# A change to a kernel

A Trainium2 kernel in raw Bass. Each change is traced through the code before it is run; then its result is given, and at the end why.

## The inputs

From the reference program:

~~~python
kernel_name = 'mk_seq_postln_d1_jaxref_r4_ed1e14'
~~~

The reference program's inputs, by name, type and shape:

~~~text
L0_attn_x: float32 [8, 512, 256]
L0_attn_Wqkv: float32 [256, 768]
L0_attn_Wout: float32 [256, 256]
L0_ffn_w1_w: float32 [1024, 256]
L0_ffn_w1_s: float32 [1024]
L0_ffn_w2_w: float32 [1024, 256]
L0_ffn_w2_s: float32 [1024]
L0_ffn_h1_w: float32 [1024, 1024]
L0_ffn_h1_s: float32 [1024]
L0_ffn_h2_w: float32 [1024, 1024]
L0_ffn_h2_s: float32 [1024]
L0_ffn_w3_w: float32 [256, 1024]
L0_ffn_w3_s: float32 [256]
~~~

## The kernel

This version passes the check below. Parts that the changes do not touch are left out, as marked.

~~~python
from contextlib import ExitStack
import numpy as np
import concourse.bass as bass
from concourse import mybir
ALU = mybir.AluOpType
ACT = mybir.ActivationFunctionType
AX = mybir.AxisListType
F32 = mybir.dt.float32
F32R = mybir.dt.float32r
U8 = mybir.dt.uint8
P = 128
NB = 8
TB = 512
NT = TB // P
D = 256
KD = D // P
H = 16
HD = D // H
HALF = HD // 2
# ... lines 20 to 24 left out
GH = 4
NG = H // GH
STEPS = NG * NT
SLOT = 64
PARTS = 3 * HD
H8 = H // 2
# ... lines 31 to 49 left out
LAG_NORM, LAG_TURN, LAG_WEIGH = 2, 3, 4
# ... lines 51 to 75 left out
OPENS = (0, 2, 3, 5)
# ... lines 77 to 95 left out
def gelu_order():
    order = {}
    for K in range(-4, TILES * PAIRS):
        p, kappa = divmod(K, TILES)
        for name, kk in raw_gelus(kappa):
            pair = p + 1 if kappa >= 24 else p
            if pair < PAIRS:
                order[pair, name, kk] = len(order)
    return order
GELU_NO = gelu_order()
def att_block(T, step):
    b, r = divmod(T - step, STEPS)
    return b if r == 0 and 0 <= b < NB else None
def split_block(T):
    b = att_block(T, SPLIT_X)
    return 2 if T == SPLIT_2 else b if b is not None and b > 2 else None
def proj_block(T, step):
    if att_block(T + 1, step) == NB - 1:
# ... lines 114 to 119 stand in the diff
    uses = []
    for kind, steps in (("A", QK_A), ("B", QK_B), ("V", V_STEP), ("P", PROJ_STEP), ("N", TURN_STEP)):
        for n, step in enumerate(steps):
            b = (proj_block if kind == "P" else att_block)(T, step)
            if b is not None and (b > 0 or step >= 0) and ((kind, n) in EARLY and (kind, b) != ("P", NB - 1)) == early:
                uses.append((kind, b, n))
    return uses
def misc_order():
    order = []
    for T in range(FFN_AT + 16 * NB):
        order += misc_uses(T, True) + misc_uses(T, False)
    return order
MISC = misc_order()
MISC_NO = {use: n for n, use in enumerate(MISC)}
def glu_unit(m, up):
    return 4 * (m // 2) + 2 * up + m % 2
def unit_of(idx):
    if idx < GLU_UNITS:
        return ("U" if idx % 4 >= 2 else "G"), 2 * (idx // 4) + idx % 2
    return "H", idx - GLU_UNITS
def slot_units(j):
    return 4 * (j + 1) if j < 4 else GLU_UNITS + j - 3
def wait_count(eng, sem, count):
    if count > 0:
        eng.wait_ge(sem, count)
def build(nc, x, xT, wqkv, wout, wffn, wh2, w3, s1, s2, sh1, sh2, s3, cos, sin, lower, upper, bias, ident, out):
    x_v = x.rearrange("(b t p) d -> b p t d", b=NB, t=NT)
    out_v = out.rearrange("(b t p) d -> b p t d", b=NB, t=NT)
    with ExitStack() as ctx:
# ... lines 149 to 153 left out
        x1_d = scratch("x1_d", (NB, P, NT, D))
# ... lines 155 to 159 left out
        def sb(name, shape, dt=F32, at=None):
            size = int(np.prod(shape[1:])) * (1 if dt == U8 else 4)
            if at is None:
                at = cursor[0]
                cursor[0] += (size + 31) // 32 * 32
            return nc.alloc_sbuf_tensor_at(name, shape, dt, offset=at)
        def bank(name):
            return ctx.enter_context(nc.psum_tensor(name, [P, 512], F32))
        def sem(name):
            return ctx.enter_context(nc.semaphore(name))
# ... lines 170 to 203 left out
        v_s = [sb(f"v_s{i}", [P, NT, H, HD, 2]) for i in range(2)]
        merged_s = [sb(f"merged_s{i}", [P, GH, P]) for i in range(2)]
        prob = [sb(f"prob{i}", [P, GH, P]) for i in range(NPROB)]
        probT = [sb(f"probT{j}", [P, GH, 2 * P]) for j in range(NT)]
        low = [sb(f"low{i}", [P, GH]) for i in range(2)]
        total = [sb(f"total{i}", [P, GH]) for i in range(2)]
        inv = [sb(f"inv{i}", [P, GH]) for i in range(2)]
        head_hi = [sb(f"head_hi{i}", [P, TB], F32R) for i in range(2)]
        head_lo = [sb(f"head_lo{i}", [P, TB], F32R) for i in range(2)]
        attT_hi, attT_lo = sb("attT_hi", [P, KD, TB], F32R), sb("attT_lo", [P, KD, TB], F32R)
        wo_hi, wo_lo = sb("wo_hi", [P, KD, D], F32R), sb("wo_lo", [P, KD, D], F32R)
        x_s = sb("x_s", [P, NT, D])
        bias_s = sb("bias_s", [P, P])
        take_s, lower_s, upper_s = (sb(n, [P, P], U8) for n in ("take_s", "lower_s", "upper_s"))
        a_end = cursor[0]
        assert a_end <= nc.sbuf_usable_end, a_end
        cursor[0] = zone_h0
        wq_f = sb("wq_f", [P, KD, 3 * D])
        wo_f = sb("wo_f", [P, KD, D])
# ... lines 223 to 228 stand in the diff
        cursor[0] = zone_q
        op_hi, op_lo = [], []
        def operand_slot(i):
            op_hi.append(sb(f"op_hi{i}", [P, QK, TB], F32R))
            op_lo.append(sb(f"op_lo{i}", [P, QK, TB], F32R))
        for i in range(2):
            operand_slot(i)
        wc_hi_lo, wc_raw = [], []
        for i in range(NW):
            wc_raw.append(sb(f"wc_raw{i}", [P, TB], at=cursor[0] + 4 * TB))
            wc_hi_lo.append(sb(f"wc{i}", [P, 2, TB], F32R))
        w3_hi = sb("w3_hi", [P, KH, D], F32R)
        w3_raw = sb("w3_raw", [P, KH, D], at=cursor[0])
        w3_lo = sb("w3_lo", [P, KH, D], F32R)
        r0, r1, r2, r3, r4 = (sb(f"r{i}", [P, QK, TB]) for i in range(5))
        raw_of = {"B11": r0, "B21": r1, "B12": r2, "B22": r3}
# ... lines 245 to 252 left out
        x1_s = sb("x1_s", [P, NT, D])
        y_s = sb("y_s", [P, NT, D])
# ... lines 255 to 257 left out
        ps_ffn = banks[0:3]
        ps_score = banks[3:5]
        ps_probT, ps_head, ps_misc = banks[5], banks[6], banks[7]
        ps_first = {("A", 0): banks[0], ("B", 0): banks[1], ("A", 1): banks[2], ("B", 1): banks[6],
                    ("V", 0): banks[7], ("V", 1): banks[5]}
        ps_tile = (banks[7], banks[0], banks[1], banks[2])
        ps_y = (banks[3:5], banks[5:7])
        ps_half = (ps_tile[QK - 1], ps_y[0][0])
        N_CONST = 9
        const_in, const_set, zero_set = sem("const_in"), sem("const_set"), sem("zero_set")
        turns_in, x0_in, x0_hi, x0_split = sem("turns_in"), [sem("x00_in"), sem("x01_in")], sem("x0_hi"), sem("x0_split")
        wattn_in = [sem("wq0_in"), sem("wq1_in"), sem("wo_in")]
        wattn_hi, wattn_split = sem("wattn_hi"), sem("wattn_split")
        xT_in, xT_hi_ready, xT_ready = sem("xT_in"), sem("xT_hi_ready"), sem("xT_ready")
        x_in = sem("x_in")
        first_done, misc_done = sem("first_done"), sem("misc_done")
        rope_read, rope_sum, qk_high, qk_low = sem("rope_read"), sem("rope_sum"), sem("qk_high"), sem("qk_low")
# ... lines 275 to 280 stand in the diff
        inv_ready, prob_ready = sem("inv_ready"), sem("prob_ready")
        head_hi_ready, att_in = sem("head_hi_ready"), [sem("att_in0"), sem("att_in1")]
        res_read = sem("res_read")
        stats_ready, mean_ready, rstd_step, rstd_ready = (
            sem("stats_ready"), sem("mean_ready"), sem("rstd_step"), sem("rstd_ready"))
        x1_ready, x1_out = sem("x1_ready"), sem("x1_out")
        bx_hi_ready, bx_ready = sem("bx_hi_ready"), sem("bx_ready")
        w_in = [sem(f"w_in{i}") for i in range(NRING)]
        w_hi_ready, w_split = sem("w_hi_ready"), sem("w_split")
        w_out = [sem(f"w_out{i}") for i in range(NRING)]
        ffn_done, tanh_ready, silu_ready, gate_ready = (
            sem("ffn_done"), sem("tanh_ready"), sem("silu_ready"), sem("gate_ready"))
        h0_hi_ready, h0_split, h1_ready = sem("h0_hi_ready"), sem("h0_split"), sem("h1_ready")
        h1_out = [sem("h1_out0"), sem("h1_out1")]
        wa_in, s_step, s_out = [sem(f"wa_in{m}") for m in range(QK)], sem("s_step"), sem("s_out")
        wc_in, wc_out = [sem(f"wc_in{i}") for i in range(NW)], [sem(f"wc_out{i}") for i in range(NW)]
        wc_hi, wc_split = sem("wc_hi"), sem("wc_split")
# ... lines 298 to 316 left out
        def move_whole(eng, g, r):
            for j in range(2):
                at, lo = HALF * (GH * g + r + 2 * j), SLOT * r
                for qk in range(2):
                    eng.dma_start(qk_s[g][lo:lo + HD, qk, j].bitcast(F32),
# ... lines 322 to 330 left out
        def _(sp):
# ... lines 332 to 357 left out
            def load_qk(b, hg):
                g, hf = 4 * b + hg, hg // 2
                sp.wait_ge(qk_out, QK_STORES * halves_made(b, hf))
                wait_count(sp, score_done, 8 * (g - 2))
                for qk in range(2):
                    for r in range(2):
                        h0 = qk * H8 + 4 * (hg % 2) + r
# ... lines 365 to 378 left out
            def move_heads(b, hg):
                g = NG * b + hg
# ... lines 381 to 383 left out
                rows = slice(64 * (hg % 2), 64 * (hg % 2) + 64)
                for dst, src in ((attT_hi, head_hi), (attT_lo, head_lo)):
                    sp.dma_start(dst[rows, hg // 2, :].bitcast(F32),
# ... lines 387 to 415 left out
            def load_raws(K):
                p, kappa = divmod(K, TILES)
# ... lines 418 to 421 left out
            def load_w(c):
                p, t = divmod(c, TILES)
                o, m = divmod(t, QK)
# ... lines 425 to 461 left out
            for T in range(STEP_END):
# ... lines 463 to 475 left out
                for hg in range(NG):
                    b = att_block(T, HEAD_STEP[hg])
                    if b is not None:
                        move_heads(b, hg)
                if T == 2:
                    load_qk(0, 2)
                for hg in range(NG):
                    b = att_block(T, QK_LOAD[hg])
                    if b is not None and (b > 0 or hg == 3):
                        load_qk(b, hg)
# ... lines 486 to 503 left out
                if T == W3_STEP:
                    sp.wait_ge(head_done, STEPS * NB)
# ... lines 506 to 530 left out
            for G in range(TILES * PAIRS):
                p, t = divmod(G, TILES)
# ... lines 533 to 548 left out
        def _(pe):
            def passes(w_h, w_l, a_h, a_l):
                return (w_h, a_h), (w_h, a_l), (w_l, a_h)
            def project_qk(acc, hf, second, kc):
                at = 2 * P * hf + P * second
                for n, (w, a) in enumerate(passes(wq_hi[:, kc, at:at + P], wq_lo[:, kc, at:at + P],
                                                  xT_hi[:, kc, :], xT_lo[:, kc, :])):
                    mm = pe.matmul(acc[:, :], w, a, start=(kc == 0 and n == 0), stop=(kc == KD - 1 and n == 2))
                return mm
            def project_v(acc, pair, kc):
                for u in range(2):
                    t = slice((2 * pair + u) * P, (2 * pair + u + 1) * P)
                    for n, (w, a) in enumerate(passes(wq_hi[:, kc, 2 * D:3 * D], wq_lo[:, kc, 2 * D:3 * D],
                                                      xT_hi[:, kc, t], xT_lo[:, kc, t])):
                        mm = pe.matmul(acc[:, u * D:(u + 1) * D], a, w, start=(kc == 0 and u == 0 and n == 0),
                                       stop=(kc == KD - 1 and n == 2), skip_group_check=True)
                return mm
            def project_out(acc, pair):
                for u in range(2):
                    t = slice((2 * pair + u) * P, (2 * pair + u + 1) * P)
                    for kc in range(KD):
                        for n, (w, a) in enumerate(passes(wo_hi[:, kc, :], wo_lo[:, kc, :],
                                                          attT_hi[:, kc, t], attT_lo[:, kc, t])):
                            mm = pe.matmul(acc[:, u * D:(u + 1) * D], a, w,
                                           start=(u == 0 and kc == 0 and n == 0),
                                           stop=(kc == KD - 1 and n == 2), skip_group_check=True)
                return mm
            def misc_free(no):
                if no == 0:
                    pe.wait_ge(v_ready, 2)
# ... lines 579 to 582 left out
                elif kind == "V":
                    pe.wait_ge(v_ready, 2 * b + n + 1)
# ... lines 585 to 588 left out
            def misc(kind, b, n):
# ... lines 590 to 593 left out
                if kind in "AB":
                    pe.wait_ge(xT_ready, b)
                    for kc in range(KD):
                        mm = project_qk(ps_misc, n, kind == "B", kc)
                elif kind == "V":
                    pe.wait_ge(xT_ready, b)
                    for kc in range(KD):
                        mm = project_v(ps_misc, n, kc)
                elif kind == "P":
                    for i in range(2):
                        pe.wait_ge(att_in[i], 32 * KD * (b + 1))
                    if acc is ps_score[0]:
                        pe.wait_ge(merged, 2 * STEPS * NB)
                    mm = project_out(acc, n)
                else:
                    pe.wait_ge(x1_ready, 2 * b + 2)
                    for t in range(NT):
                        mm = pe.transpose(acc[:, t * P:(t + 1) * P], x_s[:, t, n * P:(n + 1) * P], ident_s[:, :])
                mm.then_inc(misc_done, 1)
            def scores(T):
                b, s = divmod(T, STEPS)
                g, i = T // NT, s % NT
                src = qk_s[g % NQK]
                if i == 0:
                    pe.wait_ge(qk_in[g % NQK], qk_count(g))
                k0 = max(i - 1, 0) * P
                for j in range(2):
                    for r in range(2):
                        if j == 0:
                            wait_count(pe, merged, 2 * (T - 1) + r + 1)
                        lo = SLOT * r
                        rows = slice(lo, lo + (HD if g < WHOLE else PARTS))
                        q, k = src[rows, 0, j, i * P:(i + 1) * P], src[rows, 1, j, k0:k0 + 2 * P]
                        if g < WHOLE:
                            q, k = q.bitcast(F32), k.bitcast(F32)
                        mm = pe.matmul(ps_score[r][:, j * 2 * P:(j + 1) * 2 * P], q, k, start=True, stop=True)
                        if j == 1:
                            mm.then_inc(score_done, 1)
            def prob_transpose(T):
                pe.wait_ge(prob_ready, T + 1)
                if T == 0:
# ... lines 635 to 640 stand in the diff
            def weigh(b, hg, j):
                if j == 0:
                    pe.wait_ge(v_ready, 2 * b + 2)
                    if b == 0 and hg == 0:
                        pe.wait_ge(rope_read, 4)
# ... lines 646 to 651 stand in the diff
                                   probT[j][:, c, 0:n], start=(j == 0), stop=(j == NT - 1),
                                   skip_group_check=True)
                mm.then_inc(head_done, 1)
            def weigh_behind(T):
                b, s = divmod(T, STEPS)
                i = s % NT
                if T + LAG_WEIGH < FFN_AT:
                    tiles = ((), (0,), (1,), (2, 3))[i]
                else:
# ... lines 661 to 666 stand in the diff
                if idx < 3 and b == 0:
                    pe.wait_ge(rope_read, 4)
                    return
                if idx < 3:
                    pe.wait_ge(h1_ready, KH * (b - 1) + 5 + idx + 1)
                    return
                kind, m = unit_of(idx - 3)
                read = {"G": silu_ready, "U": gate_ready, "H": h1_ready}[kind]
                pe.wait_ge(read, KH * b + m + 1)
            def ring_ready(b, j):
                if b == 0:
                    pe.wait_ge(w_split, j + 1)
                else:
                    pe.wait_ge(w_in[j % NRING], w_count(b, j))
            def piece(b, q):
                if q < GLU_UNITS:
                    idx, part, j = q, 0, q // 4
                else:
                    h, part = H_FIRST[q - GLU_UNITS] if q < GLU_UNITS + 8 else divmod(q - GLU_UNITS, 4)
# ... lines 686 to 693 left out
                for u in range(2):
# ... lines 695 to 705 left out
                    for n, (w, a) in enumerate(passes(hi[:, at:at + P], lo[:, at:at + P], a_h, a_l)):
                        mm = pe.matmul(acc[:, :], w, a, start=(first and n == 0), stop=(last and n == 2))
                if q < GLU_UNITS or part == 3:
                    mm.then_inc(ffn_done, 1)
# ... lines 710 to 712 left out
            zeros = probT[NT - 1][:].rearrange("p c n -> p (c n)")
            pe.wait_ge(zero_set, 1)
            warm(ps_ffn[2], zeros[:, 0:P], zeros[:, 4 * P:8 * P], 3)
            pe.wait_ge(x0_split, 1)
            pe.wait_ge(wattn_split, 1)
            for hf, second, kind in ((0, 0, "A"), (0, 1, "B"), (1, 0, "A")):
                project_qk(ps_first[kind, hf], hf, second, 0)
            pe.wait_ge(x0_split, 2)
            pe.wait_ge(wattn_split, 2)
            for second, kind in enumerate("AB"):
                project_qk(ps_first[kind, 0], 0, second, 1).then_inc(first_done, 1)
            project_qk(ps_first["A", 1], 1, 0, 1).then_inc(first_done, 1)
            for kc in range(KD):
                mm = project_qk(ps_first["B", 1], 1, 1, kc)
            mm.then_inc(first_done, 1)
            pe.wait_ge(wattn_split, 3)
            for pair in range(2):
                for kc in range(KD):
# ... lines 731 to 737 stand in the diff
                scores(T)
                uses = misc_uses(T, True) + misc_uses(T, False)
                last = [use for use in uses if (use[0], use[2]) in RAMP_LAST]
                for use in uses:
                    if use not in last:
                        misc(*use)
                if not uses or T == FFN_AT - 1:
                    warm(ps_ffn[2], wq_hi[:, 0, 0:P], wq_hi[:, 1, 0:TB],
                         WARM_WHOLE if T < WHOLE * NT else WARM_STEP)
                if T >= LAG_TURN:
                    prob_transpose(T - LAG_TURN)
                if T >= LAG_WEIGH:
                    weigh_behind(T - LAG_WEIGH)
                for use in last:
                    misc(*use)
            for T in range(FFN_AT):
                attention_step(T)
            for T in range(FFN_AT, STEP_END):
                if T < STEPS * NB:
                    scores(T)
                b, f = divmod(T - FFN_AT, STEPS)
                if T < STEPS * NB + LAG_WEIGH:
                    weigh_behind(T - LAG_WEIGH)
                if T < STEPS * NB + LAG_TURN:
                    prob_transpose(T - LAG_TURN)
# ... lines 763 to 775 left out
            def third(U):
                p, u = divmod(U, ROWS)
                b, m = 2 * p + (u >= KH), u if u < KH else (QK + u - KH if u < KH + QK else u - KH - QK)
                pe.wait_ge(h2_split, U + 1)
                for t in range(NT):
# ... lines 781 to 785 left out
                    for n, (w, a) in enumerate(passes(w3_hi[:, m, :], w3_lo[:, m, :],
                                                      h2_hi[U % NH2][:, tok], h2_lo[U % NH2][:, tok])):
                        mm = pe.matmul(ps_y[b % 2][t // 2][:, (t % 2) * D:(t % 2 + 1) * D], a, w,
                                       start=(u % KH == 0 and t % 2 == 0 and n == 0),
                                       stop=(u % KH == KH - 1 and n == 2), skip_group_check=True)
                    if u % KH == KH - 1 and t % 2 == 1:
                        mm.then_inc(y_done, 1)
# ... lines 793 to 809 left out
            def halved_tile(G):
                p, t = divmod(G, TILES)
# ... lines 812 to 817 left out
                for half in range(2):
                    tok = HALVES[half]
                    for kk in range(QK):
                        at = slice(kk * P, (kk + 1) * P)
                        for n, (wt, a) in enumerate(passes(w[:, 0, at], w[:, 1, at],
                                                           op_hi[(PRODUCTS * p + o) % NOP][:, kk, tok],
                                                           op_lo[(PRODUCTS * p + o) % NOP][:, kk, tok])):
                            mm = pe.matmul(ps_half[half][:, tok], wt, a, start=(o == 5 and kk == 0 and n == 0),
                                           stop=(kk == QK - 1 and n == 2), skip_group_check=True)
                    if o == 6 and half == 0:
                        mm.then_inc(h2_mm, 1)
                        third(ROWS * PAIRS - 4)
                        third(ROWS * PAIRS - 3)
                mm.then_inc(h2_mm, 1)
            def tile(G):
                p, t = divmod(G, TILES)
                o, m = divmod(t, QK)
# ... lines 835 to 841 left out
                for kk in range(QK):
# ... lines 843 to 845 left out
                    for n, (wt, a) in enumerate(passes(w[:, 0, at], w[:, 1, at],
                                                       op_hi[O % NOP][:, kk, :], op_lo[O % NOP][:, kk, :])):
                        mm = pe.matmul(ps_tile[m][:, :], wt, a, start=(o in OPENS and kk == 0 and n == 0),
                                       stop=(kk == QK - 1 and n == 2), skip_group_check=True)
                mm.then_inc(h2_mm, 1)
            pe.wait_ge(head_read, NG * NB)
            pe.wait_ge(mask_done, STEPS * NB)
            pe.wait_ge(merged, 2 * STEPS * NB)
# ... lines 854 to 866 left out
        def _(act):
            def stage_v(b, pair, src):
                wait_count(act, head_done, STEPS * (b - 1))
                dst = v_s[b % 2][:, 2 * pair:2 * pair + 2].rearrange("p t h d x -> p (t h d) x")
                act.activation(dst[:, :, 0], src[:, :], ACT.Copy).then_inc(v_ready, 1)
            def qk_top(b, hf):
                act.wait_ge(rope_sum, rotated(b, hf))
                wait_count(act, qk_out, QK_STORES * (halves_made(b, hf) - 1))
                dst = half1_hi if b == 0 else qk_hi
                act.activation(dst[:], rope_p[:], ACT.Copy).then_inc(qk_high, 1)
            def copy_scores(T):
                for r in range(2):
                    act.wait_ge(score_done, 2 * T + r + 1)
                    wait_count(act, exp_done, T - 1)
                    act.activation(merged_s[T % 2][:, r::2, :],
                                   ps_score[r][:, :].rearrange("p (h n) -> p h n", h=2)[:, :, P:2 * P],
                                   ACT.Copy).then_inc(copied, 1)
            def exponentials(T):
                act.wait_ge(low_ready, T + 1)
                wait_count(act, probT_done, T - NPROB + 1)
                wait_count(act, inv_ready, T - 1)
                for c in range(GH):
                    a = act.activation(prob[T % NPROB][:, c, :], merged_s[T % 2][:, c, :], ACT.Exp,
# ... lines 890 to 895 stand in the diff
                wait_count(act, att_in[g % 2], 32 * (g // 2))
                act.activation(head_hi[g % 2][:, :], ps_head[:, :], ACT.Copy).then_inc(head_hi_ready, 1)
            def bx_top(b, kc):
                act.wait_ge(misc_done, MISC_NO["N", b, kc] + 1)
                wait_count(act, ffn_done, UNITS * (b - 1) + GLU_UNITS)
                act.activation(bx_hi[:, kc, :], misc_bank("N", b, kc)[:, :], ACT.Copy).then_inc(bx_hi_ready, 1)
            def gate_tanh(b, m):
                act.wait_ge(ffn_done, UNITS * b + glu_unit(m, 0) + 1)
                wait_count(act, gate_ready, KH * b + m - 1)
                act.activation(silu_s[m % 2][:], ps_ffn[glu_unit(m, 0) % 3][:, :], ACT.Tanh,
                               scale=s1_half[:, m:m + 1]).then_inc(tanh_ready, 1)
            def h0_top(b, m):
# ... lines 908 to 913 stand in the diff
                act.activation(h0_hi[:, m, :], h0_s[m % 2][:], ACT.Copy).then_inc(h0_hi_ready, 1)
            def h1_copy(b, m):
                idx = GLU_UNITS + m
                act.wait_ge(ffn_done, UNITS * b + idx + 1)
                if m < 2:
                    act.wait_ge(h0_split, KH * (b + 1))
                else:
                    act.wait_ge(h1_out[m % 2], 16 * (KH // 2 * b + m // 2))
                act.activation(h1_s[m % 2][:], ps_ffn[idx % 3][:, :], ACT.Copy).then_inc(h1_ready, 1)
            def weight_top(j):
                act.wait_ge(w_in[j % NRING], w_count(0, j))
                act.activation(ring_hi[j % NRING][:], ring_raw[j % NRING][:], ACT.Copy).then_inc(w_hi_ready, 1)
            def raw_gelu(pair, name, kk):
                raw = raw_of[name][:, kk, :]
                act.wait_ge(raw_in[name, kk], 16 * (pair + 1))
                act.activation(raw, raw, ACT.Gelu,
                               scale=sh1_s[:, kk + QK * (name[1] == "2"):kk + QK * (name[1] == "2") + 1]
                               ).then_inc(gelu_ready, 1)
            def raw_gelus_of(K):
                p, kappa = divmod(K, TILES)
# ... lines 934 to 937 left out
            def operand_top(K):
                p, kappa = divmod(K, TILES)
                o, kk = divmod(kappa, QK)
# ... lines 941 to 951 left out
                act.activation(op_hi[O % NOP][:, kk, :], source[o][:, kk, :], ACT.Copy).then_inc(op_high, 1)
            def w_top(c):
                act.wait_ge(wc_in[c % NW], 16 * (c // NW + 1))
                act.activation(wc_hi_lo[c % NW][:, 0, :], wc_raw[c % NW][:], ACT.Copy).then_inc(wc_hi, 1)
            def tile_read(G):
                p, t = divmod(G, TILES)
                m = t % QK
                act.wait_ge(h2_mm, G + 1)
                if t < QK:
                    act.activation(u2[:, m, :], ps_tile[m][:, :], ACT.Copy).then_inc(p1_ready, 1)
# ... lines 962 to 967 left out
            def h2_top(U):
                act.wait_ge(h2_ready, U + 1)
                wait_count(act, w3_done, U - NH2 + 1)
                act.activation(h2_hi[U % NH2][:], h2_s[U % NH2][:], ACT.Copy).then_inc(h2_hi_ready, 1)
            def sum_gelu(U):
                p, u = divmod(U, ROWS)
                m = u if u < KH else (QK + u - KH if u < KH + QK else u - KH - QK)
                if U == ROWS * PAIRS - 1:
                    for half in range(2):
# ... lines 977 to 982 left out
                        act.activation(h2_hi[U % NH2][:, tok], h2_s[U % NH2][:, tok], ACT.Copy).then_inc(h2_hi_ready, 1)
# ... lines 984 to 989 left out
            act.activation(wq_hi[:, 0], wq_f[:, 0], ACT.Copy).then_inc(wattn_hi, 1)
            for kc in range(KD):
                act.wait_ge(x0_in[kc], 16)
                act.activation(xT_hi[:, kc], xT_raw[:, kc], ACT.Copy).then_inc(x0_hi, 1)
            act.wait_ge(wattn_in[1], 16)
            for cols in (slice(0, 2 * D), slice(2 * D, 3 * D)):
                act.activation(wq_hi[:, 1, cols], wq_f[:, 1, cols], ACT.Copy).then_inc(wattn_hi, 1)
# ... lines 997 to 1003 left out
            for T in range(STEP_END):
                f = (T - FFN_AT) % STEPS
                b = ffn_block(T, f)
                if T == LOAD_2:
                    act.wait_ge(misc_done, MISC_NO["B", 1, 1] + 1)
                    act.dma_start(xT_raw[:], xT[2]).then_inc(xT_in, 16)
                a = att_block(T, TURN_STEP[1] + 1)
                if a is not None and a > 0:
                    bx_top(a, 1)
                if b is not None:
                    for m in SILU_EARLY.get(f, ()):
                        gate_tanh(b, m)
                for n in range(2):
                    a = att_block(T, V_STEP[n] + 1)
                    if a is not None and a > 0:
                        act.wait_ge(misc_done, MISC_NO["V", a, n] + 1)
                        stage_v(a, n, ps_misc)
                if T < STEPS * NB and T % NT:
# ... lines 1022 to 1027 stand in the diff
                a = att_block(T, TURN_STEP[0])
                if a is not None:
                    bx_top(a, 0)
                    if a == 0:
                        bx_top(a, 1)
                for hg in range(NG):
                    a = att_block(T, HEAD_STEP[hg])
                    if a is not None:
                        head_top(a, hg)
                for m in range(KH):
                    done = ffn_block(T, H1_STEP[m])
                    if done is not None:
                        h1_copy(done, m)
                for hf in range(2):
                    a = att_block(T, QK_B[hf] + 2)
                    if a is not None and a > 0:
                        qk_top(a, hf)
# ... lines 1045 to 1047 left out
                if T == WO_STEP:
                    act.wait_ge(wattn_in[2], 16)
                    act.activation(wo_hi[:], wo_f[:], ACT.Copy).then_inc(wattn_hi, 1)
# ... lines 1051 to 1053 left out
                if T == W3_SPLIT:
                    act.wait_ge(w3_scaled, 1)
                    act.activation(w3_hi[:], w3_raw[:], ACT.Copy).then_inc(w3_high, 1)
# ... lines 1057 to 1074 left out
        def _(dve):
# ... lines 1076 to 1092 left out
            def merge(T):
                for r in range(2):
                    dst = merged_s[T % 2][:, r::2, :]
                    src = ps_score[r][:, :].rearrange("p (h n) -> p h n", h=2)[:, :, 0:P]
                    if T % NT == 0:
                        dve.wait_ge(score_done, 2 * T + r + 1)
                        wait_count(dve, exp_done, T - 1)
                        dve.tensor_tensor(dst, src, bias_s[:].unsqueeze(1).broadcast_to([P, 2, P]),
                                          ALU.add).then_inc(merged, 1)
                    else:
                        dve.wait_ge(copied, 2 * (T - T // NT - 1) + r + 1)
                        dve.nop(nofuse=True)
                        dve.copy_predicated(dst, take_s[:].unsqueeze(1).broadcast_to([P, 2, P]),
                                            src).then_inc(merged, 1)
                dve.wait_ge(merged, 2 * T + 2)
                wait_count(dve, exp_done, T - 1)
                dve.tensor_reduce(low[T % 2][:], merged_s[T % 2][:], AX.X, ALU.min).then_inc(low_ready, 1)
            def masks(T):
                b, s = divmod(T, STEPS)
                g, i = T // NT, s % NT
                turned = ps_probT[:, :].rearrange("p (c n) -> p c n", c=GH)
                dve.wait_ge(probT_done, T + 1)
# ... lines 1115 to 1121 stand in the diff
            def inverse(T):
                dve.wait_ge(exp_done, T + 1)
                wait_count(dve, prob_ready, T - 1)
                dve.reciprocal(inv[T % 2][:], total[T % 2][:]).then_inc(inv_ready, 1)
            def head_low(b, hg):
                g = NG * b + hg
                dve.wait_ge(head_hi_ready, g + 1)
                dve.tensor_tensor(head_lo[g % 2][:, :], ps_head[:, :], head_hi[g % 2][:, :].bitcast(F32),
                                  ALU.subtract).then_inc(head_read, 1)
            def residual(b, pair):
                dve.wait_ge(misc_done, MISC_NO["P", b, pair] + 1)
                if pair == 0:
                    dve.wait_ge(x_in, 16 * (b + 1))
                r = x_s[:, 2 * pair:2 * pair + 2, :]
                dve.tensor_tensor(r, misc_bank("P", b, pair)[:, :].rearrange("p (t d) -> p t d", t=2), r,
                                  ALU.add).then_inc(res_read, 1)
                dve.wait_ge(res_read, 2 * b + pair + 1)
# ... lines 1139 to 1146 left out
            def normed(src, mv, pair, b, rstd_sem, ready):
                dve.wait_ge(rstd_sem, 2 * b + pair + 1)
                for u in range(2):
                    t = 2 * pair + u
                    op = dve.tensor_scalar(src[:, t, :], src[:, t, :], mv[:, t, 0:1], rstd[:, t:t + 1],
                                           ALU.subtract, ALU.mult)
                op.then_inc(ready, 1)
            def bx_low(b, kc):
                dve.wait_ge(bx_hi_ready, KD * b + kc + 1)
                dve.tensor_tensor(bx_lo[:, kc, :], misc_bank("N", b, kc)[:, :], bx_hi[:, kc, :].bitcast(F32),
                                  ALU.subtract).then_inc(bx_ready, 1)
# ... lines 1158 to 1173 left out
            def weight_bottom(j):
                dve.wait_ge(w_hi_ready, j + 1)
                dve.tensor_tensor(ring_lo[j % NRING][:], ring_raw[j % NRING][:], ring_hi[j % NRING][:].bitcast(F32),
                                  ALU.subtract).then_inc(w_split, 1)
            def operand_bottom(K):
                p, kappa = divmod(K, TILES)
                o, kk = divmod(kappa, QK)
                O = PRODUCTS * p + o
                dve.wait_ge(op_high, K + 1)
                dve.tensor_tensor(op_lo[O % NOP][:, kk, :], source[o][:, kk, :], op_hi[O % NOP][:, kk, :].bitcast(F32),
                                  ALU.subtract).then_inc(op_split, 1)
            def sum_t1(K):
                p, kappa = divmod(K, TILES)
# ... lines 1187 to 1189 left out
                dve.tensor_tensor(r2[:, kk, :], r2[:, kk, :], r0[:, kk, :], ALU.subtract).then_inc(t1_ready, 1)
            dve.wait_ge(wattn_hi, 1)
            dve.tensor_tensor(wq_lo[:, 0], wq_f[:, 0], wq_hi[:, 0].bitcast(F32), ALU.subtract).then_inc(wattn_split, 1)
            for kc in range(KD):
                dve.wait_ge(x0_hi, kc + 1)
                dve.tensor_tensor(xT_lo[:, kc], xT_raw[:, kc], xT_hi[:, kc].bitcast(F32),
                                  ALU.subtract).then_inc(x0_split, 1)
            for part, cols in enumerate((slice(0, 2 * D), slice(2 * D, 3 * D))):
                dve.wait_ge(wattn_hi, part + 2)
                dve.tensor_tensor(wq_lo[:, 1, cols], wq_f[:, 1, cols], wq_hi[:, 1, cols].bitcast(F32),
                                  ALU.subtract).then_inc(wattn_split, 1)
            dve.wait_ge(turns_in, 32)
            def first_rotate(hf, dst):
# ... lines 1203 to 1206 left out
                dve.tensor_tensor(rope_p[:, 0, :], first[:, :], cos_s[:], ALU.mult)
                dve.tensor_tensor(rope_q[:, 1, :], first[:, :], sin_s[:], ALU.mult).then_inc(rope_read, 1)
                dve.wait_ge(first_done, 2 * hf + 2)
                dve.tensor_tensor(rope_q[:, 0, :], second[:, :], sin_s[:], ALU.mult)
                dve.tensor_tensor(rope_p[:, 1, :], second[:, :], cos_s[:], ALU.mult).then_inc(rope_read, 1)
                dve.wait_ge(rope_read, 2 * hf + 2)
                dve.tensor_tensor(dst[:, 0, :], rope_p[:, 0, :], rope_q[:, 0, :], ALU.subtract)
                dve.tensor_tensor(dst[:, 1, :], rope_p[:, 1, :], rope_q[:, 1, :], ALU.add).then_inc(rope_sum, 1)
            first_rotate(0, half0)
            first_rotate(1, rope_p)
            dve.wait_ge(const_in, 16 * N_CONST)
            dve.tensor_scalar(take_s[:], bias_s[:], 1.0, None, ALU.is_gt)
            dve.tensor_scalar(lower_s[:], lower_f[:], 0.5, None, ALU.is_gt)
            dve.tensor_scalar(upper_s[:], upper_f[:], 0.5, None, ALU.is_gt).then_inc(const_set, 1)
            dve.memset(neg_half[:], -0.5).then_inc(const_set, 1)
            dve.tensor_scalar(s1_half[:], s1_s[:], 0.5, None, ALU.mult).then_inc(const_set, 1)
# ... lines 1223 to 1229 stand in the diff
                if LAG_NORM <= T < STEPS * NB + LAG_NORM:
                    inverse(T - LAG_NORM)
                if b is not None:
                    for m in GATE_EARLY.get(f, ()):
                        gating(b, m)
                a = proj_block(T, PROJ_STEP[1] + 1)
                if a is not None:
                    residual(a, 1)
                a = att_block(T, TURN_STEP[1] + 1)
                if a is not None and a > 0:
                    bx_low(a, 1)
                if b is not None:
                    for m in SILU_EARLY.get(f, ()):
                        swish(b, m)
                if T >= FFN_AT:
                    rotations(T)
                if T < STEPS * NB:
# ... lines 1247 to 1249 left out
                if LAG_TURN <= T < STEPS * NB + LAG_TURN:
                    masks(T - LAG_TURN)
# ... lines 1252 to 1264 left out
                for hg in range(NG):
                    a = att_block(T, HEAD_STEP[hg])
                    if a is not None:
                        head_low(a, hg)
# ... lines 1269 to 1282 left out
                if T == WO_STEP + 1:
                    dve.wait_ge(wattn_hi, 4)
                    dve.tensor_tensor(wo_lo[:], wo_f[:], wo_hi[:].bitcast(F32), ALU.subtract).then_inc(wattn_split, 1)
# ... lines 1286 to 1292 left out
                if T == W3_SPLIT:
                    dve.wait_ge(w3_high, 1)
                    dve.tensor_tensor(w3_lo[:], w3_raw[:], w3_hi[:].bitcast(F32), ALU.subtract).then_inc(w3_split, 1)
# ... lines 1296 to 1304 left out
            def tile_sum(G):
                p, t = divmod(G, TILES)
                o, m = divmod(t, QK)
# ... lines 1308 to 1339 left out
            def last_bottom(half):
# ... lines 1341 to 1343 left out
                dve.tensor_tensor(h2_lo[U % NH2][:, tok], h2_s[U % NH2][:, tok], h2_hi[U % NH2][:, tok].bitcast(F32),
                                  ALU.subtract).then_inc(h2_split, 1)
            def h2_bottom(U):
                dve.wait_ge(h2_hi_ready, U + 1)
                wait_count(dve, w3_done, U - NH2 + 1)
                dve.tensor_tensor(h2_lo[U % NH2][:], h2_s[U % NH2][:], h2_hi[U % NH2][:].bitcast(F32),
                                  ALU.subtract).then_inc(h2_split, 1)
            units = {TILES * p + tile_of(u): ROWS * p + u for p in range(PAIRS) for u in range(ROWS)}
            for G in range(TILES * PAIRS + 2):
                p, t = divmod(G, TILES)
# ... lines 1354 to 1375 left out
        def _(pool):
            def rotate(b, hf):
                n = 2 * b + hf
                pool.wait_ge(rope_read, 2 * n + 2)
                pool.tensor_tensor(rope_p[:, 0, :], rope_p[:, 0, :], rope_q[:, 0, :], ALU.subtract)
                pool.tensor_tensor(rope_p[:, 1, :], rope_p[:, 1, :], rope_q[:, 1, :], ALU.add).then_inc(rope_sum, 1)
            def qk_bottom(b, hf):
# ... lines 1383 to 1386 left out
                pool.tensor_tensor(lo[:], rope_p[:], hi[:].bitcast(F32), ALU.subtract).then_inc(qk_low, 1)
            def x_bottom(b):
                pool.wait_ge(xT_hi_ready, b)
                pool.tensor_tensor(xT_lo[:], xT_raw[:], xT_hi[:].bitcast(F32), ALU.subtract).then_inc(xT_ready, 1)
            def h0_bottom(b, m):
                pool.wait_ge(h0_hi_ready, KH * b + m + 1)
                pool.tensor_tensor(h0_lo[:, m, :], h0_s[m % 2][:], h0_hi[:, m, :].bitcast(F32),
                                   ALU.subtract).then_inc(h0_split, 1)
            def weight_bottom(j):
                pool.wait_ge(w_hi_ready, j + 1)
                pool.tensor_tensor(ring_lo[j % NRING][:], ring_raw[j % NRING][:], ring_hi[j % NRING][:].bitcast(F32),
                                   ALU.subtract).then_inc(w_split, 1)
# ... lines 1399 to 1416 left out
            def normalise(T):
                pool.wait_ge(inv_ready, T + 1)
                p = prob[T % NPROB]
                pool.tensor_tensor(p[:], p[:], inv[T % 2][:].unsqueeze(2).broadcast_to([P, GH, P]),
# ... lines 1421 to 1425 left out
            def sums_of_weights(m, part):
                a11, a12, a21, a22 = wa[m][:, 0:TB], wa[m][:, TB:2 * TB], wb[m][:, 0:TB], wb[m][:, TB:2 * TB]
                if part == 0:
# ... lines 1429 to 1431 left out
                    pool.tensor_tensor(a21, a11, a21, ALU.subtract).then_inc(s_step, 1)
                else:
                    pool.wait_ge(s_step, 4 * m + 2)
                    pool.tensor_tensor(a11, a22, a11, ALU.subtract).then_inc(s_step, 1)
                    pool.wait_ge(s_step, 4 * m + 3)
                    pool.tensor_tensor(a12, a12, a11, ALU.subtract).then_inc(s_step, 1)
            def operand_sums(K):
                p, kappa = divmod(K, TILES)
                if 4 <= kappa < 8:
# ... lines 1441 to 1443 left out
                    pool.tensor_tensor(r4[:, kk, :], r3[:, kk, :], r2[:, kk, :], ALU.subtract).then_inc(t3_ready, 1)
                if 5 <= kappa < 9:
                    kk = kappa - 5
                    pool.wait_ge(t1_ready, QK * p + kk + 1)
                    pool.wait_ge(op_split, TILES * p + kk + 1)
                    pool.tensor_tensor(r0[:, kk, :], r3[:, kk, :], r2[:, kk, :], ALU.subtract).then_inc(t2_ready, 1)
                if 12 <= kappa < 16:
                    kk = kappa - 12
                    pool.wait_ge(t2_ready, QK * p + kk + 1)
                    pool.wait_ge(op_split, TILES * p + QK + kk + 1)
                    pool.tensor_tensor(r1[:, kk, :], r1[:, kk, :], r0[:, kk, :], ALU.subtract).then_inc(n4_ready, 1)
            def w_bottom(c):
                pool.wait_ge(wc_hi, c + 1)
                pool.tensor_tensor(wc_hi_lo[c % NW][:, 1, :], wc_raw[c % NW][:],
                                   wc_hi_lo[c % NW][:, 0, :].bitcast(F32), ALU.subtract).then_inc(wc_split, 1)
            for pt in probT[::-1]:
# ... lines 1460 to 1471 stand in the diff
                        rotate(a, hf)
                a = proj_block(T, PROJ_STEP[0])
                if a is not None:
                    inverse_deviation(a, 0, meanvar, mean_ready, rstd_step, rstd_ready)
                a = proj_block(T, PROJ_STEP[1] + 1)
                if a is not None:
                    inverse_deviation(a, 1, meanvar, mean_ready, rstd_step, rstd_ready)
                if b is not None:
                    for m in HIGH_STEP.get(f, ()):
                        h0_bottom(b, m)
                for hf in range(2):
                    a = att_block(T, QK_B[hf] + 2)
                    if a is not None and a > 0:
                        qk_bottom(a, hf)
                for j in range(NRING):
                    if T == RAW_STEP[j] + 1:
# ... lines 1488 to 1503 left out
            for G in range(TILES * PAIRS):
                p, t = divmod(G, TILES)
# ... lines 1506 to 1515 left out
def constants():
    theta = (1.0 / 10000.0 ** (np.arange(HALF, dtype=np.float32) / HALF)).astype(np.float32)
    freqs = np.arange(TB, dtype=np.float32)[:, None] * theta[None, :]
    scale = np.array([-1.0 / np.sqrt(HD), 1.0], np.float32)[:, None, None, None]
# ... lines 1520 to 1564 left out
~~~

## The check

Each version is built for the chip and then run in the instruction-level simulator with its race detector on. The run must end, and the outputs must be finite and agree with the reference within bounds. A version can fail by a data race, a semaphore race, a deadlock, NaN or inf, wrong values, a read of memory that it has not written, or a refusal by the build. The simulator fills memory that was never written with NaN and refuses most reads of bytes that still belong to an earlier tile.

## Change 1, to the kernel above

~~~diff
--- before.py
+++ after.py
@@ -114,6 +114,9 @@
         return NB - 1
     b = att_block(T, step)
     return b if b != NB - 1 else None
+def plain_count(T):
+    T = min(T, STEPS - 1)
+    return T - T // NT
 def ffn_block(T, step=0):
     return att_block(T, FFN_AT + step)
 def misc_uses(T, early):
@@ -223,6 +226,7 @@
         lower_f, upper_f = sb("lower_f", [P, P]), sb("upper_f", [P, P])
         half1_hi, half1_lo = sb("half1_hi", [P, 2, TB], F32R), sb("half1_lo", [P, 2, TB], F32R)
         half0 = sb("half0", [P, 2, TB])
+        vdiff = sb("vdiff", [P, NT - 1, H, HD, 2])
         assert cursor[0] <= zone_h0_end
         cursor[0] = zone_q
         wa, wb = ([sb(f"{n}{m}", [P, HID]) for m in range(QK)] for n in ("wa", "wb"))
@@ -275,6 +279,8 @@
         qk_out = sem("qk_out")
         qk_in = [sem(f"qk_in{i}") for i in range(NQK)]
         v_ready = sem("v_ready")
+        plain_done, vdiff_ready = sem("plain_done"), sem("vdiff_ready")
+        upper_clear = sem("upper_clear")
         score_done, copied, merged, low_ready = sem("score_done"), sem("copied"), sem("merged"), sem("low_ready")
         exp_done, probT_done, mask_done = sem("exp_done"), sem("probT_done"), sem("mask_done")
         head_done, head_read = sem("head_done"), sem("head_read")
@@ -635,6 +641,8 @@
                     pe.wait_ge(v_ready, 2)
                 else:
                     pe.wait_ge(mask_done, T)
+                    if T <= STEPS:
+                        wait_count(pe, plain_done, plain_count(T - 1))
                 for c in range(GH):
                     mm = pe.transpose(ps_probT[:, c * P:(c + 1) * P], prob[T % NPROB][:, c, :], ident_s[:, :])
                 mm.then_inc(probT_done, 1)
@@ -646,6 +654,19 @@
                     else:
                         pe.wait_ge(head_read, NG * b + hg)
                 n = 2 * P if j < NT - 1 else P
+                if b == 0 and j > 0:
+                    pe.wait_ge(vdiff_ready, 1)
+                    for c in range(GH):
+                        mm = pe.matmul(ps_head[32 * c:32 * c + 32, j * P:(j + 1) * P],
+                                       vdiff[:, j - 1, hg * GH + c].rearrange("p d x -> p (d x)"),
+                                       probT[j][:, c, 0:P], start=False, stop=(j == NT - 1), skip_group_check=True)
+                    if j < NT - 1:
+                        for c in range(GH):
+                            mm = pe.matmul(ps_head[32 * c:32 * c + 32, (j + 1) * P:(j + 2) * P],
+                                           v_s[0][:, j, hg * GH + c].rearrange("p d x -> p (d x)"),
+                                           probT[j][:, c, P:2 * P], start=False, stop=False, skip_group_check=True)
+                    mm.then_inc(head_done, 1)
+                    return
                 for c in range(GH):
                     mm = pe.matmul(ps_head[32 * c:32 * c + 32, j * P:j * P + n],
                                    v_s[b % 2][:, j, hg * GH + c].rearrange("p d x -> p (d x)"),
@@ -661,6 +682,8 @@
                     tiles = range(NT) if i == NT - 1 else ()
                 if tiles:
                     pe.wait_ge(mask_done, T + 1)
+                    if b == 0:
+                        wait_count(pe, plain_done, plain_count(T))
                 for j in tiles:
                     weigh(b, s // NT, j)
             def bank_free(b, idx):
@@ -731,7 +754,7 @@
                     mm = project_v(ps_first["V", pair], pair, kc)
                 mm.then_inc(first_done, 1)
             pe.wait_ge(const_in, 16 * N_CONST)
-            pe.wait_ge(zero_set, 6)
+            pe.wait_ge(zero_set, 7)
             warm(ps_score[0], wq_hi[:, 0, 0:P], wq_hi[:, 1, 0:TB], WARM_FIRST)
             pe.wait_ge(rope_read, 4)
             def attention_step(T):
@@ -890,6 +913,12 @@
                                        bias=low[T % 2][:, c:c + 1], scale=-1.0,
                                        accum_out=total[T % 2][:, c:c + 1])
                 a.then_inc(exp_done, 1)
+            def plain(T):
+                g, i = divmod(T, NT)
+                act.wait_ge(mask_done, T + 1)
+                wait_count(act, head_done, NT * (g - 1) + i)
+                act.activation(probT[i - 1][:, :, P:2 * P], ps_probT[:, :].rearrange("p (c n) -> p c n", c=GH),
+                               ACT.Copy).then_inc(plain_done, 1)
             def head_top(b, hg):
                 g = NG * b + hg
                 act.wait_ge(head_done, NT * (g + 1))
@@ -908,6 +937,7 @@
                 act.wait_ge(gate_ready, KH * b + m + 1)
                 if b == 0:
                     act.wait_ge(qk_out, QK_STORES)
+                    act.wait_ge(head_done, STEPS)
                     for g in range(WHOLE):
                         act.wait_ge(qk_in[g], qk_count(g))
                 wait_count(act, ffn_done, UNITS * b)
@@ -1022,6 +1052,8 @@
                     copy_scores(T)
                 if 1 <= T < STEPS * NB + 1:
                     exponentials(T - 1)
+                if LAG_TURN <= T < STEPS + LAG_TURN and (T - LAG_TURN) % NT:
+                    plain(T - LAG_TURN)
                 for m in HIGH_STEP.get(f, ()):
                     if b is not None:
                         h0_top(b, m)
@@ -1115,7 +1147,9 @@
                 wait_count(dve, head_done, NT * (g - 1) + i + 1)
                 dve.nop(nofuse=True)
                 op = dve.copy_predicated(probT[i][:, :, 0:P], lower_s[:].unsqueeze(1).broadcast_to([P, GH, P]), turned)
-                if i > 0:
+                if i > 0 and b > 0:
+                    if b == 1 and s < NT:
+                        dve.wait_ge(upper_clear, i)
                     op = dve.copy_predicated(probT[i - 1][:, :, P:2 * P],
                                              upper_s[:].unsqueeze(1).broadcast_to([P, GH, P]), turned)
                 op.then_inc(mask_done, 1)
@@ -1223,7 +1257,7 @@
             dve.wait_ge(const_set, 3)
             dve.tensor_tensor(s12_half[:], s1_half[:], s2_s[:], ALU.mult).then_inc(const_set, 1)
             dve.wait_ge(const_set, 4)
-            dve.wait_ge(zero_set, 6)
+            dve.wait_ge(zero_set, 7)
             for T in range(STEP_END):
                 f = (T - FFN_AT) % STEPS
                 b = ffn_block(T, f)
@@ -1460,12 +1494,22 @@
                 pool.memset(pt[:], 0.0).then_inc(zero_set, 1)
             for v in v_s:
                 pool.memset(v[:].rearrange("p t h d x -> p (t h d) x")[:, :, 1], 0.0).then_inc(zero_set, 1)
+            pool.memset(vdiff[:].rearrange("p t h d x -> p (t h d) x")[:, :, 1], 0.0).then_inc(zero_set, 1)
             qk_bottom(0, 1)
             for T in range(STEP_END):
                 f = (T - FFN_AT) % STEPS
                 b = ffn_block(T, f)
                 if LAG_NORM <= T < STEPS * NB + LAG_NORM:
                     normalise(T - LAG_NORM)
+                if T == 1:
+                    pool.wait_ge(v_ready, 2)
+                    v = v_s[0][:].rearrange("p t h d x -> p t (h d) x")[:, :, :, 0]
+                    pool.tensor_tensor(vdiff[:].rearrange("p t h d x -> p t (h d) x")[:, :, :, 0], v[:, 1:NT], v[:, 0:NT - 1],
+                                       ALU.subtract).then_inc(vdiff_ready, 1)
+                if T in (18, 19, 20):
+                    j = T - 18
+                    pool.wait_ge(head_done, STEPS - NT + j + 1)
+                    pool.memset(probT[j][:, :, P:2 * P], 0.0).then_inc(upper_clear, 1)
                 for hf in range(2):
                     a = att_block(T, QK_B[hf] + 1)
                     if a is not None and a > 0:
~~~

### Trace

1. The hunks in order.
- `plain_count(T)`: clamps T to STEPS-1 = 15 and returns T - T//4.
- `vdiff` [P, 3, 16, 16, 2] fp32 in the zone that starts at `zone_h0`.
- New semaphores `plain_done`, `vdiff_ready`, `upper_clear`.
- `prob_transpose`: also waits `plain_done` for T <= 16.
- `weigh`: for b == 0, j > 0, products with `vdiff` and `v_s[0]` into `ps_head`.
- `weigh_behind`: waits `plain_done` in block 0.
- `zero_set` waits rise from 6 to 7 (PE, DVE).
- ACT `plain(T)`: copies all of `ps_probT` into `probT[i-1][:, :, P:2P]`.
- `h0_top`: waits `head_done` 16 in block 0.
- ACT loop: calls `plain(T-2)` when (T-2)%4 != 0 and T < 18.
- `masks`: no upper copy in block 0; in block 1's first group a wait on `upper_clear`.
- Pool: memset of odd `vdiff` lanes, subtraction at T == 1, memsets of `probT[0..2]` upper halves at T = 18, 19, 20.

2. Algebra. Before, query tile i got v[i]·lower(turned) + v[i-1]·upper(turned). Now it gets v[i-1]·turned + (v[i]-v[i-1])·lower(turned). These agree if lower and upper split all 128 keys. `merged_s` holds one score per column, chosen by `take_s`, and `total` sums all 128 columns, so every column carries weight once; the masks must therefore partition them. The mask constants are left out, but this normalisation requires it. Tile 0 has no previous tile: j = 0 keeps the old path with `v_s[0][:,0]` and lower, correct.

3. Index check. j=1: `vdiff[:,0]` = v[1]-v[0] into columns 128..255; `v_s[0][:,1]` times the upper half into 256..383. j=3: `vdiff[:,2]` into 384..511, no second product. Each block of columns from 128 on receives exactly its two terms.

4. Do the accumulate flags survive? j=0 with `start=True` covers columns 0..255 per quadrant c and clears the rest of that bank × quadrant. j=1 with `start=False` adds at 128..255 (bits set) and overwrites at 256..383 (bits clear), as the Trainium skill's PSUM page states. j=2 adds at 256..383 and overwrites 384..511; j=3 adds. Each quadrant is cleared only once per head group.

5. `head_done` count. The new path increments once, on its last matmul, then returns: for j<3 the last c of the second loop, for j=3 of the first. MATMULs complete in program order, so this covers both loops. Four per group, 16 per block, unchanged.

6. `plain_done` count. Indices 1, 2, 3, 5, ... give plain_count(1)=1, (3)=3, (4)=3, (5)=4, (15)=12. `prob_transpose(T)` waits plain_count(T-1): T=1 waits 0, T=2 waits 1, T=16 waits 12. So PE cannot overwrite `ps_probT` while ACT reads it. ACT waits `mask_done` T+1, after DVE's last read of the bank; DVE's next read follows the next transpose. No two engines share bank 5 at once.

7. Does `plain` overwrite unread weights? For g=2, i=3 it waits `head_done` 4+3 = 7, which is group 1's tile 2, exactly the reader of `probT[2]`. For g=0 the count is negative or at most zero and skipped. The zero fill comes before it through DVE's `zero_set` 7 and `mask_done`.

8. `zero_set`: 4 probT + 2 v_s + 1 vdiff = 7. PE's first wait of 1 still means `probT[3]`, memset first. Pool does all seven before `qk_bottom(0, 1)`, so no new wait precedes them.

9. `vdiff` operands. Reading `v_s[0]` needs `v_ready` 2, both pairs of block 0; both sides are [P, 3, 256] at step 2, all SBUF, legal on GpSimd. Odd lanes are zeroed and covered by 7 on PE. PE waits `vdiff_ready` 1. `stage_v(2, ...)` overwrites `v_s[0]` after `head_done` 16, which follows the subtraction through PE. The call that stages block 0 is left out; PE's existing `v_ready` 2 at transpose 0 needs it too.

10. Space. The zone holds 6144 + 2048 + 1024 + 8192 + 4096 = 21504 bytes; `vdiff` adds 3·512·4 = 6144, giving 27648. `GLU_UNITS` is 16 from `slot_units`, so KH = 8 and one h0 half is 16384 bytes. The old content already exceeds one, so both halves (32768) plausibly form the zone; its definition is left out. Reuse: `h0_top` waits `head_done` 16 before writing, and Pool's `h0_bottom` follows `h0_hi_ready`. `vdiff` has no reader after that.

11. Stale upper halves in block 1. `upper_s` leaves lower entries untouched, so the full copies must be zeroed. Pool waits 13+j: group 3's tile j consumed. DVE at T=17, 18, 19 waits `upper_clear` 1, 2, 3, one for each `probT[i-1]`. Later groups follow on DVE, and the entries stay zero. A single in-order producer feeds the semaphore.

12. Does this wait cycle? Pool step 18 runs `normalise(16)`, then needs tile 0 at PE step 17. Pool 19 runs `normalise(17)`, then needs PE step 18, whose transpose 16 needs `prob_ready` 17 (already given). Pool 20 needs PE step 19; transpose 17 there needs `prob_ready` 18, given at the head of Pool 19, and `mask_done` 17, i.e. masks(16), i = 0, with no `upper_clear` wait. masks(17) on DVE step 19 needs Pool 18. No cycle, taking FFN_AT beyond 19, as block 0's projection must precede its FFN.

13. Does `plain` in the ACT loop cycle? ACT step T waits masks(T-2) on DVE step T, behind merge(T), which needs `copy_scores(T)`, issued earlier in that same ACT step. masks(T-2) needs transpose T-2, `normalise(T-2)`, inverse(T-2), then exponentials(T-2) from ACT step T-1. PE's transpose needs plain(T-3), also ACT step T-1. All edges go back. Some later ACT calls are left out, yet PE would have to need one in the same step.

14. Is the bare `dve.wait_ge(upper_clear, i)` before `copy_predicated` a fault? Other waits there are followed by `dve.nop(nofuse=True)`. The wait still orders the copy as written; the reason for the nop is not printed and the Trainium skill does not say. This stays a residual build risk.

15. Weighing. No printed line yields a certain or possible failure. The riskiest new access is ACT's read of `ps_probT` with its full write into `probT[i-1]`; `mask_done` T+1 and PE's plain_count(T-1) close the bank, and Pool's memsets with `upper_clear` close the leftover data. The zone limit and the missing nop are the remaining doubts. The forecast is a pass.

Verdict before the run: it passes the check (chance of passing: 73 in 100).

### Result

The version passed the check. It also gave the right result on a Trainium2 chip.

## Why change 1 passed

A near version failed with a data race:

~~~text
PsumBankConflict: PSUM bank conflict (core 0): DVE READ(bank5) and the earlier Activation READ(bank5) both use PSUM bank 5, partitions 0-31, and nothing orders them: the earlier instruction is Activation instruction #36 and engine DVE is only synchronized with Activation instructions through #30.
Prior Instruction I-10226 : ACT Activation wait:S[probT_done]>=2 out=[dt.float32@probT0_104_set+128:[[1024, 128], [256, 4], [1, 128]]] in=[dt.float32@bank5_set:[[512, 128], [1, 512]], 0, 1, 0] func=ActivationFunctionType.Copy  update:S[plain_done]++1
[cut]
~~~

From that version to this one:

~~~diff
--- before.py
+++ after.py
@@ -916,5 +916,5 @@
             def plain(T):
                 g, i = divmod(T, NT)
-                act.wait_ge(probT_done, T + 1)
+                act.wait_ge(mask_done, T + 1)
                 wait_count(act, head_done, NT * (g - 1) + i)
                 act.activation(probT[i - 1][:, :, P:2 * P], ps_probT[:, :].rearrange("p (c n) -> p c n", c=GH),
~~~

The riskiest access is `plain(T)`: ACT reads all of `ps_probT` (bank 5), and `masks(T)` on DVE copies from the same bank as `turned`. `masks` waits for `probT_done` at T + 1; if `plain` waits for the same count, nothing orders the two reads.

The version that passed makes ACT wait `act.wait_ge(mask_done, T + 1)`. `mask_done` is incremented by the last copy of `masks(T)`, so ACT reads only after DVE's read has completed.

The near version waits `probT_done` instead. Its message shows `wait:S[probT_done]>=2` with output `probT0` at +128, which is `plain(1)`. It calls this ACT read and a DVE read of bank 5 unordered. The DVE instruction is not named; likely it is the `lower_s` copy of `masks(1)`.

The message supplies the rule: two engines may not use one PSUM bank and quadrant unordered, reads included. The Trainium skill's PSUM page agrees: ScalarE-read with VectorE-read on one bank and quadrant raised the collision error on trn2 and returned wrong data.

The other side is closed by PE. `prob_transpose(T)` waits `plain_count(T - 1)`: 1 at T = 2 and 12 at T = 16. So no new transpose, and no later DVE read, starts before ACT has finished.

The trace in hindsight. Step 6 decided it: it named `mask_done` T + 1 and the PE count.

False throughout is the lag: LAG_TURN is 3, while 2 is LAG_NORM.
- Step 1, "calls plain(T-2)", "(T-2)%4 != 0" and "T < 18": `plain(T-3)`, (T-3)%4 != 0, T < 19.
- Step 12, "transpose 16", "prob_ready 17": PE step 18 runs transpose 15, needing `prob_ready` 16. "transpose 17", "prob_ready 18", "mask_done 17": PE step 19 runs transpose 16, needing 17, given on Pool 18, and `mask_done` 16, from `masks(15)`, which is i = 3 of block 0 and has no `upper_clear` wait either. "masks(17) on DVE step 19": step 20.
- Step 13, "masks(T-2) on DVE step T": `masks(T-3)`; "exponentials(T-2) from ACT step T-1" is true of that index, but the chain of `masks(T-3)` starts at `exponentials(T-3)`, step T-2; "plain(T-3), also ACT step T-1": `plain(T-3)` is ACT step T, and transpose T-3 needs `plain(T-4)`, step T-1.

The corrected edges still go back.

The pass settles the mask partition, the zone limit and the missing nop. Steps 2, 9, 10, 12 and 13 leaned on left-out lines.

To carry over. When a second engine is added as a reader of a PSUM bank, check that its wait is on the first reader's completion and not only on the write that both read, and that the next write waits for the new reader.
